# A change to a kernel

A Trainium2 kernel in raw Bass. Each change is traced through the code before it is run; then its result is given, and at the end why.

## The inputs

The reference program's inputs, by name, type and shape:

~~~text
x: float32 [64, 32, 256]
ctx_1024: float32 [64, 257, 256]
mask_Bx1xS2_ik1: int32 [64, 1, 257]
L0_xattn_Wq: float32 [256, 256]
L0_xattn_bq: float32 [256]
L0_xattn_Wk: float32 [256, 256]
L0_xattn_bk: float32 [256]
L0_xattn_Wv: float32 [256, 256]
L0_xattn_bv: float32 [256]
L0_xattn_Wo: float32 [256, 256]
L0_xattn_bo: float32 [256]
L0_xattn_g0: float32 [256]
L0_xattn_beta0: float32 [256]
L0_attn_W_q: float32 [256, 256]
L0_attn_W_k: float32 [256, 256]
L0_attn_W_v: float32 [256, 256]
L0_attn_W_b: float32 [256, 4]
L0_attn_conv_w_q: float32 [256, 4]
L0_attn_conv_w_k: float32 [256, 4]
L0_attn_conv_w_v: float32 [256, 4]
L0_attn_fir_short_w: float32 [4, 64, 3]
L0_attn_fir_long_w: float32 [4, 64, 31]
L0_attn_W_fuse1: float32 [1024, 512]
L0_attn_b_fuse1: float32 [512]
L0_attn_W_fuse2: float32 [512, 16]
L0_attn_b_fuse2: float32 [16]
L0_attn_others_log_tau: float32 [4]
L0_attn_norm_w: float32 [64]
L0_attn_W_o: float32 [256, 256]
L0_ffn_W1: float32 [8, 1024, 256]
L0_ffn_W2: float32 [8, 256, 1024]
L0_ffn_Wr: float32 [8, 256]
L1_xattn_Wq: float32 [256, 256]
L1_xattn_bq: float32 [256]
L1_xattn_Wk: float32 [256, 256]
L1_xattn_bk: float32 [256]
L1_xattn_Wv: float32 [256, 256]
L1_xattn_bv: float32 [256]
L1_xattn_Wo: float32 [256, 256]
L1_xattn_bo: float32 [256]
L1_attn_Wq: float32 [1024, 256]
L1_attn_Wk: float32 [256, 256]
L1_attn_Wv: float32 [256, 256]
L1_attn_Wo: float32 [256, 1024]
L1_attn_q_norm_w: float32 [64]
L1_attn_k_norm_w: float32 [64]
L1_ffn_gate_w: float32 [16, 256]
L1_ffn_bias_e: float32 [16]
L1_ffn_up_w: float32 [16, 128, 256]
L1_ffn_down_w: float32 [16, 256, 128]
L1_ffn_shared_up: float32 [512, 256]
L1_ffn_shared_down: float32 [256, 512]
~~~

## The kernel

This version passes the check below. Parts that the changes do not touch are left out, as marked.

~~~python
from contextlib import ExitStack
import numpy as np
import concourse.bass as bass
from concourse import mybir
F32 = mybir.dt.float32
F32R = mybir.dt.float32r
I32 = mybir.dt.int32
ALU = mybir.AluOpType
ACT = mybir.ActivationFunctionType
AX = mybir.AxisListType
P = 128
B, L, D = 64, 32, 256
DC = D // P
NK = 257
ROWS = B * L
NT = ROWS // P
NP = NT // 2
BT = P // L
NG = ROWS // 512
# ... lines 20 to 27 left out
    def up(self, by=1):
        self.raised += by
        return self.sem, by
    def at(self, n):
        return self.sem, self.held + n
class Layer:
    def __init__(self, K, tag):
        self.K, self.tag, self.ctx, self.sigs = K, tag, ExitStack(), []
# ... lines 36 to 65 left out
def cols(t, width=P):
    return slice(t * width, (t + 1) * width)
# ... lines 68 to 71 left out
def add_bias(e, out, src, bias):
    if e.engine == mybir.EngineType.Activation:
        return e.activation(out, src, ACT.Identity, bias=bias)
    return e.tensor_scalar(out, src, bias, None, ALU.add)
class RowStats:
    def __init__(self, Y, src, eps):
        self.K, self.src, self.eps = Y.K, src, eps
# ... lines 79 to 81 left out
        K = self.K
# ... lines 83 to 95 left out
        K = self.K
        e.wait_ge(*self.var.at(1))
        e.activation(K.std[:, :], K.std[:, :], ACT.Sqrt).then_inc(*self.root.up())
class NormTranspose:
    def __init__(self, Y, xnT=None, parts=None, logits=None, rows=None):
        self.K, self.xnT, self.parts, self.logits, self.rows = Y.K, xnT, parts, logits, rows
# ... lines 102 to 108 left out
    def dve(self, e):
        K = self.K
        for t in range(NT + 4):
# ... lines 112 to 125 left out
            if self.logits and 0 <= u < NT:
                _, n, dst = self.logits
# ... lines 128 to 133 left out
    def pe(self, e):
        K = self.K
        for t in range(NT + 2):
# ... lines 137 to 145 left out
            if self.logits and u >= 0:
                w, n, _ = self.logits
# ... lines 148 to 155 left out
        K = self.K
# ... lines 157 to 164 left out
class FeatureGemm:
    def __init__(self, Y, name, w, inT, finish):
        self.K, self.w, self.inT, self.finish = Y.K, w, inT, finish
        self.mm = Y.sig("pe", name)
        self.ev = [Y.sig(who, f"{name}{m}") for m, (who, _) in enumerate(finish)]
    def pe(self, e):
        for g in range(NG):
# ... lines 172 to 178 left out
    def take(self, e, who):
        for g in range(NG):
# ... lines 181 to 184 left out
    def wait_taken(self, e):
        for s in self.ev:
            e.wait_ge(*s.at(NG))
class OutputRows:
    def __init__(self, Y, name, inT, w, kc):
        self.K, self.inT, self.w, self.kc = Y.K, inT, w, kc
# ... lines 191 to 207 left out
        K.x_loaded = loaded.at(48)
# ... lines 209 to 228 left out
def cross_attention_0(K):
    I = K.ins
    with Layer(K, "a0") as Y:
# ... lines 232 to 292 left out
        with K.nc.Block() as block:
# ... lines 294 to 405 left out
            def _(e):
                for i in range(NP + 1):
# ... lines 408 to 413 left out
                    for t in range(2 * i, 2 * i + 2) if i < NP else ():
# ... lines 415 to 419 left out
                        e.activation(pr[:, s, :], sm[:, s, :], ACT.Exp, bias=neg[:, s:s + 1],
# ... lines 421 to 465 left out
TAPS, SHORT, LONG = 4, 3, 31
FIR_TAPS = [(n, sh) for sh in range(1, LONG) for n in range(4) if sh < (SHORT if n < 2 else LONG)]
def conv_tap(g, n, sh):
    return 18 * g + 6 * (n // 2) + 2 * (sh - 1) + n % 2 + 1
def delta_attention(K):
    I = K.ins
    with Layer(K, "b0") as Y:
# ... lines 473 to 478 left out
        bf1 = sb("bf1", [P, 4])
        f2 = sb("f2", [P, 4, 16])
# ... lines 481 to 491 left out
        with Layer(K, "b0a") as Z:
# ... lines 493 to 496 left out
            T = NormTranspose(Z, xnT, logits=(wb, H0, beta))
# ... lines 498 to 501 left out
            with K.nc.Block() as block:
                @block.sync
                def _(e):
# ... lines 505 to 509 left out
                    e.dma_start(bf1[:, :], I["L0_attn_b_fuse1"]).then_inc(*ld_2.up(16))
                    e.dma_start(f2[:, :, :], features(I["L0_attn_W_fuse2"])).then_inc(*ld_2.up(16))
# ... lines 512 to 516 left out
                def _(e):
# ... lines 518 to 521 left out
                    for g in range(NG):
# ... lines 523 to 528 left out
                            done.then_inc(*t_mm.up())
                    for t in range(NT):
                        s = t % 2
                        e.wait_ge(*a_sq.at(t + 1))
                        if t >= 2:
                            e.wait_ge(*v_n.at(t - 1))
                        for c in range(4):
                            done = e.matmul(K.ps[:, s, 2 * c:2 * c + 2], sq[:, s, c, :], K.headsel, start=True, stop=True)
                        done.then_inc(*t_n.up())
                @block.scalar
                def _(e):
                    N.act(e)
                    T.act(e)
                    e.wait_ge(*T.lg.at(NT))
                    e.activation(beta[:, :, :], beta[:, :, :], ACT.Sigmoid).then_inc(*a_sig.up())
                    e.wait_ge(*ld_1.at(80))
                    for g in range(NG):
                        for n in range(8):
                            if n < 6:
                                j, m = jobs[n]
                                e.wait_ge(*t_mm.at(6 * g + n + 1))
                                e.activation(cv[:, n, :], K.ps[:, n, :], ACT.Copy,
                                             scale=conv[:, j, m, TAPS - 1:TAPS]).then_inc(*a_tap.up())
                            if n >= 2:
                                j, m = jobs[n - 2]
                                dst = (qk[:, m, :], qk[:, 2 + m, :], F[:, m, :])[j]
                                e.wait_ge(*v_tap.at(conv_tap(g, n - 2, TAPS - 1)))
                                e.activation(dst[:, cols(g, 512)], cv[:, n - 2, :], ACT.Silu).then_inc(*a_silu.up())
                    e.wait_ge(*a_silu.at(6 * NG))
                    for t in range(NT):
                        if t >= 2:
                            e.wait_ge(*t_n.at(t - 1))
                        e.activation(sq[:, t % 2, :, :], qk[:, :, cols(t)], ACT.Square).then_inc(*a_sq.up())
                    e.wait_ge(*v_n.at(NT))
                    e.activation(rn[:, :, :], rn[:, :, :], ACT.Sqrt).then_inc(*a_root.up())
                @block.vector
                def _(e):
                    N.dve(e)
                    T.dve(e)
                    for g in range(NG):
                        for pair in (0, 2, 4):
                            for sh in range(1, TAPS):
                                for n in (pair, pair + 1):
                                    j, m = jobs[n]
                                    if sh == 1:
                                        e.wait_ge(*a_tap.at(6 * g + n + 1))
                                    else:
                                        e.wait_ge(*v_tap.at(conv_tap(g, n, sh - 1)))
                                    src = K.ps[:, n, :].rearrange("p (b l) -> p b l", l=L)[:, :, 0:L - sh]
                                    acc = cv[:, n, :].rearrange("p (b l) -> p b l", l=L)[:, :, sh:L]
                                    e.scalar_tensor_tensor(acc, src, conv[:, j, m, TAPS - 1 - sh:TAPS - sh], acc,
                                                           ALU.mult, ALU.add).then_inc(*v_tap.up())
                    for t in range(NT):
                        e.wait_ge(*t_n.at(t + 1))
                        e.tensor_scalar(rn[:, t, :], K.ps[:, t % 2, 0:8], 1e-6, None, ALU.add).then_inc(*v_n.up())
                    e.wait_ge(*a_root.at(1))
                    e.reciprocal(rn[:, :, :], rn[:, :, :]).then_inc(*v_inv.up())
                    e.wait_ge(*v_inv.at(1))
                    e.wait_ge(*a_sig.at(1))
                    e.tensor_tensor(ab[:, :, :], beta[:, :, :], rn[:, :, 4:8], ALU.mult).then_inc(*v_ab.up())
                    e.wait_ge(*v_ab.at(1))
                    e.tensor_tensor(cb[:, :, :], ab[:, :, :], rn[:, :, 4:8], ALU.mult)
        delta_solve(K, xnT, qk, F, fir, dr, rn, cb, ab, f2, bf1, bf2, lg, ld_2)
        mixture_gates(K, lg, gates, ltau)
        delta_mix(K, F, dr, gates, wo, nw)
def delta_solve(K, xnT, qk, F, fir, dr, rn, cb, ab, f2, bf1, bf2, lg, ld_2):
    H2 = NT // 2
    with Layer(K, "b0s") as Y:
        sb = Y.sb
        AS = sb("AS", [P, NT, 2, H0, L])
        A, M = (sb(n, [P, 2, L, L]) for n in "AM")
        step = sb("step", [P, L * L // 4])
        f1 = sb("f1", [P, 8, 512])
        hid0 = sb("hid0", [P, 4, 512])
        ld_f, d_AS, d_Mt = Y.sigs_of("dma", "f1 AS Mt")
        ld_A, d_M = ([Y.sig("dma", f"{n}{h}") for h in range(2)] for n in "AM")
        ld_Mt = [Y.sig("dma", f"Mt{h}") for h in range(2)]
        t_G, t_o, t_oT, t_h, t_lg = Y.sigs_of("pe", "G o oT h lg")
        a_fir, a_oT, a_h = Y.sigs_of("act", "fir oT h")
        v_A, v_S, v_v, v_fir, v_mul, v_M, v_o, v_lg = Y.sigs_of("dve", "A S v fir mul M o lg")
# ... lines 609 to 615 stand in the diff
            return t.unsqueeze(2).to_broadcast([P, H0, n])
        def by_bank(ap):
            return ap.rearrange("p (c b) l -> p c b l", b=2)
        def source(k, g):
            return (xnT[:, k, cols(g, 512)] if k < 2 else F[:, k, cols(g, 512)] if k < 6 else qk[:, k - 6, cols(g, 512)])
        def fir_done(n):
            return n * len(FIR_TAPS)
        pairs = K.pairs.rearrange("t (b i) w h j -> w h (t b) i j", b=BT)
        turned = K.turned.rearrange("n (h m) j i -> n m j h i", h=H0)
        with K.nc.Block() as block:
            @block.sync
            def _(e):
                e.dma_start(f1[:, :, :], features(K.ins["L0_attn_W_fuse1"])).then_inc(*ld_f.up(16))
                for half in range(2):
                    for t in range(H2 * half, H2 * half + H2):
                        e.wait_ge(*v_S.at(t + 1))
                        e.wait_ge(*v_A.at(t + 1))
                        e.dma_start(K.pairs[t], AS[:, t, :, :, :]).then_inc(*d_AS.up(16))
                    e.wait_ge(*d_AS.at(16 * H2 * (half + 1)))
                    for w, dst in enumerate((A, M)):
                        for h in range(H0):
                            e.dma_start(dst[L * h:L * h + L, half, :, :],
                                        pairs[w, h, L * half:L * half + L, :, :]).then_inc(*ld_A[half].up(16))
                for half in range(2):
                    e.wait_ge(*v_M.at((L - 1) * (half + 1)))
                    e.dma_start(K.turned[half], M[:, half, :, :]).then_inc(*d_M[half].up(16))
                    e.wait_ge(*d_M[half].at(16))
                    for t in range(H2):
                        e.dma_start(turned_M(H2 * half + t), turned[half, BT * t:BT * t + BT, :, :, :].rearrange(
                            "m j h i -> (m j) h i")).then_inc(*ld_Mt[half].up(16))
            @block.tensor
            def _(e):
                def grams(t):
                    s = t % 2
                    if t >= 2:
                        e.wait_ge(*v_v.at(t - 1))
                    for h in range(H0):
                        rows = slice(64 * (h % 2), 64 * (h % 2) + 64)
                        for b in range(BT):
                            at = slice(P * t + L * b, P * t + L * b + L)
                            out, col = K.ps[L * b:L * b + L, 2 * s + h % 2, :], L * (h // 2)
                            e.matmul(out[:, col:col + L], qk[rows, 2 + h // 2, at], qk[rows, 2 + h // 2, at],
                                     start=True, stop=True)
                            e.matmul(out[:, P + col:P + col + L], qk[rows, 2 + h // 2, at], qk[rows, h // 2, at],
                                     start=True, stop=True)
                    for c in range(DC):
                        done = e.transpose(K.ps[:, 2 * s, D + c * P:D + (c + 1) * P], F[:, c, cols(t)], K.ident[:, :])
                    done.then_inc(*t_G.up())
                def outputs(t):
                    e.wait_ge(*ld_Mt[t // H2].at(16 * H2))
                    e.wait_ge(*v_v.at(t + 1))
                    if t >= 2:
                        e.wait_ge(*v_o.at(t - 1))
                    for h in range(H0):
                        for b in range(BT):
                            rows = slice(L * b, L * b + L)
                            done = e.matmul(K.ps[rows, 4 + t % 2, DV0 * h:DV0 * h + DV0], turned_M(t)[rows, h, :],
                                            dr[rows, t, DV0 * h:DV0 * h + DV0], start=True, stop=True)
                    done.then_inc(*t_o.up())
                def turn_o(t):
                    e.wait_ge(*v_o.at(t + 1))
                    if t >= 2:
                        e.wait_ge(*a_oT.at(t - 1))
# ... lines 679 to 692 stand in the diff
                    if g >= 2:
# ... lines 694 to 725 stand in the diff
                    e.wait_ge(*t_oT.at(t + 1))
                    e.activation(qk[:, 0:2, cols(t)], K.ps[:, 6 + t % 2, 0:D].rearrange(
                        "p (c n) -> p c n", c=DC), ACT.Copy).then_inc(*a_oT.up())
                def hidden(g):
                    for m in range(4):
# ... lines 731 to 737 stand in the diff
                        e.activation(F[:, dst, cols(half, ROWS // 2)], F[:, src, cols(half, ROWS // 2)], ACT.Copy,
                                     scale=fir[:, src, at - 1:at]).then_inc(*a_fir.up())
# ... lines 740 to 749 stand in the diff
                taps = [0]
                def fir_taps(n):
                    for k in range(taps[0], min(taps[0] + n, 2 * len(FIR_TAPS))):
                        half, j = divmod(k, len(FIR_TAPS))
                        n, sh = FIR_TAPS[j]
                        if sh == 1:
                            e.wait_ge(*a_fir.at(4 * half + n + 1))
                        else:
                            e.wait_ge(*v_fir.at(fir_done(half) + FIR_TAPS.index((n, sh - 1)) + 1))
                        src, dst, at = n % 2, 2 + n, (SHORT, SHORT + LONG)[n // 2]
                        x = F[:, src, cols(half, ROWS // 2)].rearrange("p (b l) -> p b l", l=L)[:, :, 0:L - sh]
                        acc = F[:, dst, cols(half, ROWS // 2)].rearrange("p (b l) -> p b l", l=L)[:, :, sh:L]
                        e.scalar_tensor_tensor(acc, x, fir[:, src, at - 1 - sh:at - sh], acc,
                                               ALU.mult, ALU.add).then_inc(*v_fir.up())
                        taps[0] += 1
                def taken(t):
                    s = t % 2
                    banks = K.ps[:, 2 * s:2 * s + 2, :]
                    e.wait_ge(*t_G.at(t + 1))
                    e.tensor_tensor(by_bank(AS[:, t, 0, :, :]), banks[:, :, 0:2 * L].rearrange("p b (c l) -> p c b l", c=2),
                                    by_bank(by_head(cb[:, t, :], L)), ALU.mult).then_inc(*v_A.up())
                    e.tensor_tensor(by_bank(AS[:, t, 1, :, :]), banks[:, :, P:P + 2 * L].rearrange("p b (c l) -> p c b l", c=2),
                                    by_bank(K.causal.unsqueeze(1).to_broadcast([P, H0, L])), ALU.mult).then_inc(*v_S.up())
                    e.tensor_tensor(heads(dr[:, t, :]), heads(banks[:, 0, D:2 * D]), by_head(ab[:, t, :], DV0), ALU.mult).then_inc(*v_v.up())
                def solve(half, first, last):
                    if first == L - 1:
                        e.wait_ge(*ld_A[half].at(16 * 2 * H0))
                    for i in range(first, last - 1, -1):
                        n = L - i
                        done = (L - 1) * half + L - 1 - i
                        if done:
                            e.wait_ge(*v_M.at(done))
                        part = step[:, 0:i * n].rearrange("p (j r) -> p j r", j=i)
                        e.tensor_tensor(part, M[:, half, i, i:L].unsqueeze(1).to_broadcast([P, i, n]),
                                        A[:, half, i, 0:i].unsqueeze(2).to_broadcast([P, i, n]), ALU.mult).then_inc(*v_mul.up())
                        fir_taps(1)
                        e.wait_ge(*v_mul.at(done + 1))
                        e.tensor_tensor(M[:, half, 0:i, i:L], M[:, half, 0:i, i:L], part, ALU.subtract).then_inc(*v_M.up())
                def outputs(t):
                    e.wait_ge(*t_o.at(t + 1))
                    e.tensor_tensor(heads(dr[:, t, :]), heads(K.ps[:, 4 + t % 2, 0:D]), by_head(rn[:, t, 0:4], DV0),
                                    ALU.mult).then_inc(*v_o.up())
                def logits(g):
                    e.wait_ge(*t_lg.at(g + 1))
                    e.tensor_tensor(lg[:, 4 * g:4 * g + 4, :, :].rearrange("p t h g -> p t (h g)"),
                                    K.ps[:, 4 + g % 2, 256:320].rearrange("p (t g) -> p t g", t=4),
# ... lines 796 to 813 stand in the diff
def mixture_gates(K, lg, gates, ltau):
    with Layer(K, "b0g") as Y:
        raw, fl, mx, tot = (Y.sb(n, [P, NT, H0]) for n in ("raw", "fl", "mx", "tot"))
        tau = Y.sb("tau", [P, H0])
        oth = Y.sb("oth", [P, NT, H0, 3])
        a_sig, a_tau, a_exp = Y.sigs_of("act", "sig tau exp")
        v_itau, v_scl, v_max, v_sub, v_sum, v_inv, v_floor, v_pval, v_rest, v_scale = Y.sigs_of(
            "dve", "itau scl max sub sum inv floor pval rest scale")
        def over(t):
            return t[:, :, :].unsqueeze(3).to_broadcast([P, NT, H0, 3])
        with K.nc.Block() as block:
            @block.scalar
            def _(e):
                e.activation(tau[:, :], ltau[:, :], ACT.Exp).then_inc(*a_tau.up())
                e.activation(raw[:, :, :], lg[:, :, :, 3], ACT.Sigmoid).then_inc(*a_sig.up())
                e.wait_ge(*v_sub.at(1))
                e.activation(oth[:, :, :, :], oth[:, :, :, :], ACT.Exp).then_inc(*a_exp.up())
            @block.vector
            def _(e):
                e.wait_ge(*a_tau.at(1))
                e.reciprocal(tau[:, :], tau[:, :]).then_inc(*v_itau.up())
                e.wait_ge(*v_itau.at(1))
                e.tensor_tensor(oth[:, :, :, :], lg[:, :, :, 0:3],
                                tau[:, :].unsqueeze(1).unsqueeze(3).to_broadcast([P, NT, H0, 3]), ALU.mult).then_inc(*v_scl.up())
                e.wait_ge(*v_scl.at(1))
                e.tensor_reduce(mx[:, :, :], oth[:, :, :, :], AX.X, ALU.max).then_inc(*v_max.up())
                e.wait_ge(*v_max.at(1))
                e.tensor_tensor(oth[:, :, :, :], oth[:, :, :, :], over(mx), ALU.subtract).then_inc(*v_sub.up())
                e.wait_ge(*a_sig.at(1))
                e.tensor_scalar(fl[:, :, :], raw[:, :, :], 0.09, 0.9, ALU.mult, ALU.add).then_inc(*v_floor.up())
                e.wait_ge(*v_floor.at(1))
                e.tensor_tensor(raw[:, :, :], raw[:, :, :], fl[:, :, :], ALU.mult).then_inc(*v_pval.up())
                e.wait_ge(*v_pval.at(1))
                e.tensor_copy(gates[:, :, :, 3], raw[:, :, :])
                e.tensor_scalar(fl[:, :, :], raw[:, :, :], -1.0, 1.0, ALU.mult, ALU.add).then_inc(*v_rest.up())
                e.wait_ge(*a_exp.at(1))
                e.tensor_reduce(tot[:, :, :], oth[:, :, :, :], AX.X, ALU.add).then_inc(*v_sum.up())
                e.wait_ge(*v_sum.at(1))
                e.reciprocal(tot[:, :, :], tot[:, :, :]).then_inc(*v_inv.up())
                e.wait_ge(*v_inv.at(1))
                e.wait_ge(*v_rest.at(1))
                e.tensor_tensor(tot[:, :, :], tot[:, :, :], fl[:, :, :], ALU.mult).then_inc(*v_scale.up())
                e.wait_ge(*v_scale.at(1))
                e.tensor_tensor(gates[:, :, :, 0:3], oth[:, :, :, :], over(tot), ALU.mult)
def delta_mix(K, F, dr, gates, wo, nw):
    with Layer(K, "b0m") as Y:
        pm = Y.sb("pm", [P, 2, 4, D])
        ss = Y.sb("ss", [P, NT, H0])
        sq = Y.sb("sq", [P, 2, D])
        t_T, t_oT, t_o = Y.sigs_of("pe", "T oT o")
        a_sq, a_root, a_oT = Y.sigs_of("act", "sq root oT")
        v_p, v_a0, v_a1, v_ss, v_eps, v_inv, v_n, v_x = Y.sigs_of("dve", "p a0 a1 ss eps inv n x")
        p_p3 = Y.sig("pool", "p3")
        def by_head(ap):
            return ap.rearrange("p (h v) -> p h v", h=H0)
        def gate(t, g):
            return gates[:, t, :, g].unsqueeze(2).to_broadcast([P, H0, DV0])
        with K.nc.Block() as block:
            @block.tensor
            def _(e):
                for t in range(NT):
                    s = t % 2
                    if t >= 2:
                        e.wait_ge(*v_p.at(3 * (t - 1)))
                    for c in range(6):
                        done = e.transpose(K.ps[:, 2 * s + c // 4, cols(c % 4)], F[:, c, cols(t)], K.ident[:, :])
                    done.then_inc(*t_T.up())
                for t in range(NT + 1):
                    if t < NT:
                        s = t % 2
                        e.wait_ge(*v_n.at(t + 1))
                        if t >= 2:
                            e.wait_ge(*a_oT.at(t - 1))
                        for c in range(DC):
                            done = e.transpose(K.ps[:, 4 + s, cols(c)], K.xnb[:, s, cols(c)], K.ident[:, :])
                        done.then_inc(*t_oT.up())
                    if t:
                        u, s = t - 1, (t - 1) % 2
                        e.wait_ge(*a_oT.at(u + 1))
                        if u >= 2:
# ... lines 894 to 904 left out
            def _(e):
# ... lines 906 to 912 left out
                for t in range(NT):
# ... lines 914 to 917 left out
                    e.activation(K.xs[:, s, :, :], K.ps[:, 4 + s, 0:D].rearrange("p (c n) -> p c n", c=DC),
                                 ACT.Copy, scale=nw[:, 0:1]).then_inc(*a_oT.up())
# ... lines 920 to 954 left out
        self.K, self.rank, self.gt, self.eq, self.p, self.n = K, rank, gt, eq, p, n
# ... lines 956 to 962 left out
        before = self.K.before[:, 0:self.n, 0:self.n].unsqueeze(1).to_broadcast(shape)
# ... lines 964 to 969 left out
def experts_0(K):
    I = K.ins
    E, FC, H = E0, FC0, BLOCK // P
    WIDE = FC0 * D
    with Layer(K, "f0") as Y:
# ... lines 975 to 981 left out
        with Layer(K, "f0r") as Z:
# ... lines 983 to 1000 left out
            T = NormTranspose(Z, rows=xr, logits=(wr, E, rl))
# ... lines 1002 to 1151 left out
        a_xT, a_r, a_h, a_y = Y.sigs_of("act", "xT silu high y")
# ... lines 1153 to 1155 left out
        with K.nc.Block() as block:
# ... lines 1157 to 1216 left out
            def _(e):
# ... lines 1218 to 1226 left out
                def hidden(j):
                    s = j % 2
                    e.wait_ge(*v_xT.at(j + 1))
                    e.wait_ge(*v_w1.at(j + 1))
                    for q in range(4):
                        if j:
                            e.wait_ge(*a_r.at(4 * (j - 1) + q + 1))
                        for n in range(2):
                            for c in range(DC):
                                done = product3(e, K.ps[:, 2 + q, cols(n, BLOCK)], [w[:, s, c, cols(2 * q + n)] for w in w1],
                                                [x[:, s, c, :] for x in xT], c == 0, c == DC - 1)
                        done.then_inc(*t_h.up())
                def outputs(j):
                    s = j % 2
                    e.wait_ge(*v_w2.at(j + 1))
                    e.wait_ge(*v_l.at(4 * j + 4))
                    if j >= 2:
                        e.wait_ge(*a_y.at(j - 1))
                    for n in range(H):
                        for f in range(FC):
                            done = product3(e, K.ps[:, 6 + s, cols(n, D)], [x[:, s, f, cols(n)] for x in h],
                                            [w[:, s, f, :] for w in w2], f == 0, f == FC - 1)
                    done.then_inc(*t_y.up())
                turn(0)
                for j in range(BLOCKS + 1):
                    if j + 1 < BLOCKS:
                        turn(j + 1)
                    if j < BLOCKS:
                        hidden(j)
                    if j:
                        outputs(j - 1)
            @block.scalar
            def _(e):
# ... lines 1260 to 1264 left out
                def high(j, q):
# ... lines 1266 to 1268 left out
                    e.activation(h[0][:, j % 2, 2 * q:2 * q + 2, :], hr[:, q, :, :], ACT.Copy).then_inc(*a_h.up())
# ... lines 1270 to 1289 left out
            def _(e):
# ... lines 1291 to 1302 left out
                for j in range(BLOCKS):
                    if j + 1 < BLOCKS:
                        turned(j + 1)
                    for q in range(4):
                        e.wait_ge(*a_h.at(4 * j + q + 1))
# ... lines 1308 to 1319 left out
def cross_attention_1(K):
    I = K.ins
    HG, NE = 4, NK + 1
    with Layer(K, "a1") as Y:
# ... lines 1324 to 1386 left out
        with K.nc.Block() as block:
# ... lines 1388 to 1412 left out
            def _(e):
# ... lines 1414 to 1431 left out
                def outputs(b):
                    e.wait_ge(*v_M.at(b + 1))
                    for g in range(HG):
                        half = slice(64 * (g % 2), 64 * (g % 2) + 64)
                        done = e.matmul(K.ps[half, 7, L * (g // 2):L * (g // 2) + L], mo[:, b % 2, g, :], K.eye, start=True, stop=True)
                    done.then_inc(*t_O.up())
# ... lines 1438 to 1469 left out
                for b in range(B + 2):
# ... lines 1471 to 1473 left out
                    if b >= 2:
                        outputs(b - 2)
# ... lines 1476 to 1483 left out
            def _(e):
# ... lines 1485 to 1490 left out
                for b in range(B + 2):
                    if b < B:
# ... lines 1493 to 1495 left out
                        for c in range(DC):
                            e.activation(kT[:, b % 2, c, :], K.ps[:, 4 + c, 0:NK], ACT.Identity,
                                         bias=bk[:, c:c + 1]).then_inc(*a_K.up())
                    if b >= 2:
                        u = b - 2
                        e.wait_ge(*t_O.at(u + 1))
                        for c in range(DC):
                            done = e.activation(qT[:, c, cols(u, L)], K.ps[:, 7, cols(c, L)], ACT.Identity, bias=bv[:, c:c + 1])
# ... lines 1504 to 1512 left out
                    if b < B:
# ... lines 1514 to 1518 left out
                        for g in range(HG):
                            e.activation(pr[:, b % 2, g, :], K.ps[:, g, 0:NK], ACT.Exp, bias=neg[:, b % 2, g:g + 1],
# ... lines 1521 to 1589 left out
def self_attention(K):
    I = K.ins
    HQ, HT, W = 16, 20, 64
    with Layer(K, "s") as Y:
# ... lines 1594 to 1601 left out
        with Layer(K, "sq") as Z:
# ... lines 1603 to 1613 left out
            half = [slice(0, 32), slice(32, 64)]
            def banks(s):
                return K.ps[:, 3 * s:3 * s + 3, :].rearrange("p b n -> p (b n)")[:, 0:HT * W].rearrange("p (h n) -> p h n", n=W)
            with K.nc.Block() as block:
# ... lines 1618 to 1684 left out
                def _(e):
# ... lines 1686 to 1688 left out
                    for n, (lo, hi) in enumerate(((0, HQ), (HQ, HT))):
# ... lines 1690 to 1692 left out
                        for a, b in (half, half[::-1]):
# ... lines 1694 to 1697 left out
                    for t in range(NT + 1):
                        if t < NT:
# ... lines 1700 to 1704 left out
                            for a, b in (half, half[::-1]):
# ... lines 1706 to 1852 left out
def experts_1(K):
    I = K.ins
    E, G, EA = 16, 4, 20
    with Layer(K, "g") as Y:
        sb = Y.sb
        wr = sb("wr", [P, DC, E])
        bias = sb("bias", [P, E])
# ... lines 1860 to 1869 left out
        with Layer(K, "gr") as Z:
            gt, eq = (Z.sb(n, [P, NT * E * E]) for n in ("gt", "eq"))
            N = RowStats(Z, K.x, 1e-5)
            T = NormTranspose(Z, parts=(xnH, xnL), logits=(wr, E, s_))
# ... lines 1874 to 1879 left out
            with K.nc.Block() as block:
                @block.sync
                def _(e):
                    e.dma_start(wr[:, :, :], features(I["L1_ffn_gate_wT"])).then_inc(*ld_r.up(16))
                    e.dma_start(bias[:, :], I["L1_ffn_bias_e"].partition_broadcast(P)).then_inc(*ld_r.up(16))
# ... lines 1885 to 1898 left out
                def _(e):
# ... lines 1900 to 1903 left out
                    e.tensor_tensor(sc[:, :, :], s_[:, :, :], bias[:, :].unsqueeze(1).to_broadcast([P, NT, E]), ALU.add).then_inc(*v_sc.up())
# ... lines 1905 to 1936 left out
        a_r, a_s, a_h = Y.sigs_of("act", "relu square high")
        v_l, v_y = Y.sigs_of("dve", "low y")
        jobs = [(x, g) for x in range(EA) for g in range(NG)]
        with K.nc.Block() as block:
# ... lines 1941 to 1950 left out
            def _(e):
                for x in range(EA):
                    s = x % 2
                    e.wait_ge(*ld_w[s].at(32 * (x // 2 + 1)))
                    if x >= 2:
                        e.wait_ge(*t_y.at(2 * NG * (x - 1)))
# ... lines 1957 to 1960 left out
            def _(e):
                def hidden(n):
                    x, g = jobs[n]
                    e.wait_ge(*p_w.at(x + 1))
                    if n >= 4:
                        e.wait_ge(*a_r.at(n - 3))
                    for c in range(DC):
                        done = product3(e, K.ps[:, n % 4, :], [w[:, x % 2, cols(c)] for w in w1],
                                        [t[:, c, cols(g, 512)] for t in (xnH, xnL)], c == 0, c == DC - 1)
                    done.then_inc(*t_h.up())
                def outputs(n):
                    x, g = jobs[n]
                    e.wait_ge(*v_l.at(n + 1))
                    for half in range(2):
                        bank = 4 + 2 * (n % 2) + half
                        if n >= 2:
                            e.wait_ge(*v_y.at(2 * n + half - 3))
                        for t in range(2):
                            done = product3(e, K.ps[:, bank, cols(t, D)], [q[:, n % 4, cols(2 * half + t)] for q in h],
                                            [w[:, x % 2, D:2 * D] for w in w1], True, True)
                        done.then_inc(*t_y.up())
                for n in range(len(jobs) + 2):
                    if n < len(jobs):
                        hidden(n)
                    if n >= 2:
                        outputs(n - 2)
            @block.scalar
            def _(e):
                for n in range(len(jobs)):
# ... lines 1990 to 1998 left out
                    e.activation(h[0][:, n % 4, :], hr[:, n % 2, :], ACT.Copy).then_inc(*a_h.up())
            @block.vector
            def _(e):
                for n in range(len(jobs) + 2):
                    if n < len(jobs):
                        e.wait_ge(*a_h.at(n + 1))
                        e.tensor_tensor(h[1][:, n % 4, :], hr[:, n % 2, :], h[0][:, n % 4, :].bitcast(F32), ALU.subtract).then_inc(*v_l.up())
                    if n >= 2:
                        m = n - 2
                        x, g = jobs[m]
                        for half in range(2):
                            e.wait_ge(*t_y.at(2 * m + half + 1))
                            for t in range(2):
                                row = 4 * g + 2 * half + t
                                done = e.scalar_tensor_tensor(K.x[:, row, :], K.ps[:, 4 + 2 * (m % 2) + half, cols(t, D)],
# ... lines 2014 to 2018 left out
        K = Kern(nc, ctx, ins, out)
        K.x = K.sb("x", [P, NT, D])
        K.xnb = K.sb("xnb", [P, 2, D])
        K.xs = K.sb("xs", [P, 4, DC, P])
        K.bn = K.sb("bn", [P, NT, 6])
        K.mv = K.sb("mv", [P, NT, 2])
        K.std = K.sb("std", [P, NT])
        K.rstd = K.sb("rstd", [P, NT])
        K.ident = K.sb("ident", [P, P])
        K.masks = K.sb("masks", [P, MASK_COLS])
        K.before = K.sb("before", [P, 16, 16])
        K.pairs = nc.dram_tensor("pairs", (NT, P, 2, H0, L), F32, kind="Internal").ap()
        K.turned = nc.dram_tensor("turned", (2, P, L, L), F32, kind="Internal").ap()
        K.rows = nc.dram_tensor("rows", (ROWS, D), F32, kind="Internal").ap()
        K.outs = nc.dram_tensor("outs", (BLOCKS * BLOCK, D), F32, kind="Internal").ap()
        at = MASK_AT
        K.eye, K.causal, K.headsel = (K.masks[:, at[n][0]:at[n][1]] for n in ("eye", "causal", "headsel"))
        K.under, K.ones, K.steps, K.turns, K.lane, K.lanes, K.chunks = (
            K.masks[:, at[n][0]:at[n][1]] for n in ("under", "ones", "steps", "turns", "lane", "lanes", "chunks"))
        K.head16, K.diag16 = (K.masks[:, at[n][0]:at[n][1]] for n in ("head16", "diag16"))
        K.ps = ctx.enter_context(nc.psum_tensor("ps", [P, 8, 512], F32))
# ... lines 2040 to 2061 left out
    at, n = {}, 0
    for k, v in parts.items():
        at[k] = (n, n + v.shape[1])
# ... lines 2065 to 2113 left out
    up = np.concatenate([a["L1_ffn_up_w"], a["L1_ffn_shared_up"].reshape(4, P, D)], axis=0)
# ... lines 2115 to 2132 left out
~~~

## The check

Each version is built for the chip and then run in the instruction-level simulator with its race detector on. The run must end, and the outputs must be finite and agree with the reference within bounds. A version can fail by a data race, a semaphore race, a deadlock, NaN or inf, wrong values, a read of memory that it has not written, or a refusal by the build. The simulator fills memory that was never written with NaN and refuses most reads of bytes that still belong to an earlier tile. The race detector takes semaphore waits and drains, with what follows from them, as order. Queue order serves between TensorE's matmuls and transposes, except in the row-tile case below; on another engine it does not order a compute instruction's write after an earlier compute instruction's read, whatever the distance. It also counts as data races, when nothing orders them, two engines on one PSUM bank and 32-partition quadrant, reads included; two matmuls from different row tiles of one tiling mode into one bank and quadrant; and two Pool instructions in which different Q7 cores both read or both write the same 16 partitions, the cores being counted from each operand's start partition. A wait on an engine's compute instruction covers its earlier compute instructions. Most reads of SBUF or PSUM bytes last written under another tensor's name are refused, padding included.

## Change 1, to the kernel above

~~~diff
--- before.py
+++ after.py
@@ -609,7 +609,9 @@
         def turned_M(t):
             return AS[:, t, 1, :, :]
         def hid(g, m):
-            return A[:, m // 2, 16 * (m % 2):16 * (m % 2) + 16, :].rearrange("p i j -> p (i j)") if g % 2 else hid0[:, m, :]
+            if g % 2:
+                return AS[:, 4 * m:4 * m + 4, 0, :, :].rearrange("p t h l -> p t (h l)")
+            return hid0[:, m, :].rearrange("p (t n) -> p t n", t=4)
         def heads(ap):
             return ap.rearrange("p (h l) -> p h l", h=H0)
         def by_head(t, n):
@@ -679,14 +681,18 @@
                     for c in range(DC):
                         done = e.transpose(K.ps[:, 6 + t % 2, cols(c)], dr[:, t, cols(c)], K.ident[:, :])
                     done.then_inc(*t_oT.up())
-                def fuse(g):
+                def fuse_most(g):
                     e.wait_ge(*v_fir.at(fir_done(g // 2 + 1)))
-                    e.wait_ge(*a_oT.at(4 * g + 4))
                     for m in range(4):
                         if g:
                             e.wait_ge(*a_h.at(4 * g + m - 3))
-                        for k in range(8):
-                            done = e.matmul(K.ps[:, m, :], f1[:, k, cols(m)], source(k, g), start=(k == 0), stop=(k == 7))
+                        for k in range(6):
+                            e.matmul(K.ps[:, m, :], f1[:, k, cols(m)], source(k, g), start=(k == 0), stop=False)
+                def fuse_rest(g):
+                    e.wait_ge(*a_oT.at(4 * g + 4))
+                    for m in range(4):
+                        for k in range(6, 8):
+                            done = e.matmul(K.ps[:, m, :], f1[:, k, cols(m)], source(k, g), start=False, stop=(k == 7))
                         done.then_inc(*t_h.up())
                 def logits(g):
                     e.wait_ge(*a_h.at(4 * g + 4))
@@ -694,32 +700,30 @@
                         e.wait_ge(*v_lg.at(g - 1))
                     for t in range(4):
                         for k in range(4):
-                            done = e.matmul(K.ps[:, 4 + g % 2, 256 + 16 * t:256 + 16 * t + 16], hid(g, k)[:, cols(t)], f2[:, k, :],
+                            done = e.matmul(K.ps[:, 4 + g % 2, 256 + 16 * t:256 + 16 * t + 16], hid(g, k)[:, t, :], f2[:, k, :],
                                             start=(k == 0), stop=(k == 3))
                     done.then_inc(*t_lg.up())
+                def half_outputs(half):
+                    for t in range(H2 * half, H2 * half + H2 + 1):
+                        if t < H2 * half + H2:
+                            outputs(t)
+                        if t > H2 * half:
+                            turn_o(t - 1)
                 for t in range(NT):
                     grams(t)
-                for t in range(H2 + 1):
-                    if t < H2:
-                        outputs(t)
-                    if t:
-                        turn_o(t - 1)
+                e.wait_ge(*v_v.at(NT))
                 e.wait_ge(*ld_f.at(16))
+                fuse_most(0)
+                half_outputs(0)
+                fuse_rest(0)
                 e.wait_ge(*ld_2.at(96))
-                e.wait_ge(*v_v.at(NT))
-                fuse(0)
-                for t in range(H2, NT + 1):
-                    if t < NT:
-                        outputs(t)
-                    if t > H2:
-                        turn_o(t - 1)
-                fuse(1)
-                logits(0)
-                fuse(2)
-                logits(1)
-                fuse(3)
-                logits(2)
-                logits(3)
+                for g in range(1, NG):
+                    fuse_most(g)
+                    if g == 2:
+                        half_outputs(1)
+                    fuse_rest(g)
+                    logits(g - 1)
+                logits(NG - 1)
             @block.scalar
             def _(e):
                 def turned_o(t):
@@ -731,7 +735,7 @@
                         e.wait_ge(*t_h.at(4 * g + m + 1))
                         if g >= 2:
                             e.wait_ge(*t_lg.at(g - 1))
-                        e.activation(hid(g, m), K.ps[:, m, :], ACT.Gelu, bias=bf1[:, m:m + 1]).then_inc(*a_h.up())
+                        e.activation(hid(g, m), K.ps[:, m, :].rearrange("p (t n) -> p t n", t=4), ACT.Gelu, bias=bf1[:, m:m + 1]).then_inc(*a_h.up())
                 for half in range(2):
                     for n in range(4):
                         src, dst, at = n % 2, 2 + n, (SHORT, SHORT + LONG)[n // 2]
@@ -740,10 +744,10 @@
                 e.wait_ge(*ld_2.at(96))
                 for t in range(H2):
                     turned_o(t)
-                hidden(0)
-                for t in range(H2, NT):
-                    turned_o(t)
-                for g in range(1, NG):
+                for g in range(NG):
+                    if g == 2:
+                        for t in range(H2, NT):
+                            turned_o(t)
                     hidden(g)
             @block.vector
             def _(e):
@@ -796,18 +800,16 @@
                                     bf2[:, :].unsqueeze(1).to_broadcast([P, 4, 16]), ALU.add).then_inc(*v_lg.up())
                 for t in range(NT):
                     taken(t)
-                    fir_taps(2)
+                    fir_taps(2 if t < H2 else 3)
                 solve(0, L - 1, 1)
                 fir_taps(1)
                 solve(1, L - 1, 18)
                 for t in range(H2):
                     outputs(t)
                 solve(1, 17, 1)
-                fir_taps(8)
+                fir_taps(2 * len(FIR_TAPS))
                 for t in range(H2, NT):
                     outputs(t)
-                    fir_taps(2)
-                fir_taps(len(FIR_TAPS))
                 e.wait_ge(*ld_2.at(96))
                 for g in range(NG):
                     logits(g)
~~~

### Trace

1. The hunks in order.
- `hid`: odd g moves from tile `A` to `AS[:, 4m:4m+4, 0]`; both forms become [P, 4, 128].
- PE `fuse` splits into `fuse_most` (k 0..5, banks 0-3, waits `v_fir`, `a_h`) and `fuse_rest` (k 6, 7, wait `a_oT`, increment `t_h`).
- PE `logits` indexes `hid(g, k)[:, t, :]`. The PE order changes through `half_outputs`, and `v_v.at(NT)` moves earlier.
- ACT `hidden` reads its bank as [P, 4, 128].
- ACT order: turned 0..7, hidden 0, 1, turned 8..15, hidden 2, 3.
- DVE: tap counts 2 then 3 in `taken`, and all remaining taps before the second `outputs` loop.

2. Shapes of `hid`. `AS` is [P, 16, 2, H0, 32]. `A` is loaded by `dst[L * h:L * h + L...]` over 128 partitions, so H0 = 4 and (h l) = 128. Odd g gives [P, 4, 128] with a t-step of 256 elements. m = 0 takes t 0..3 and m = 3 takes t 12..15. Even g gives 512 = 4 x 128. The bank rearranged to (4, 128) matches, and column t*128+n keeps its meaning. Each `[:, t, :]` is a [128, 128] stationary operand. `AS` and `hid0` come from the same `sb` with no dtype argument. No tile is added, so space is unchanged.

3. Does ACT overwrite `AS` slot 0 while it is still needed? `taken` writes it, and the only reader is `e.dma_start(K.pairs[t], AS[:, t, :, :, :])`, 16 times. `hidden(1)` writes t 0..15 once `t_h` reaches 5..8. `fuse_rest(1)` waits `a_oT.at(8)`, which needs `t_oT` 8, then `v_o` 8. DVE issues `outputs(0..7)` after `solve(1, 31, 18)`, whose first step waits `ld_A[1].at(128)`. Sync issues those eight loads only after `d_AS.at(16 * 8 * 2)` = 256, all sixteen stores. The Trainium skill's DMA page says the full count means the data has landed, so every slot 0 read is over. That closes the WAR.

4. Slot 1 receives `turned_M` by DMA, possibly for half 1 while ACT writes slot 0. The bytes differ: slot 0 covers elements 0..127 of each t, slot 1 covers 128..255. PE `outputs(8..15)` reads slot 1 only. The old `A` could not have served here, since solve(1) may still read it; the new code leaves `A` alone. `hidden(3)` rewrites slot 0 after `t_lg.at(2)`, that is, after `logits(1)` read it. `hidden(2)` rewrites `hid0` after `t_lg.at(1)`.

5. Tap counts. `FIR_TAPS` has 2*4 + 28*2 = 64 entries, so 128 in all. `taken` gives 8*2 + 8*3 = 40; solve(0, 31, 1) adds 31, giving 71; one more gives 72; solve(1, 31, 18) adds 14, giving 86; solve(1, 17, 1) adds 17, giving 103. `fir_taps(128)` is clipped by `min` and reaches 128. Tap 64 waits `a_fir.at(5)`, which ACT raises up front with no wait on PE. Three taps together remain sound: each waits on its own n at sh-1 through `v_fir`.

6. Banks 0-3 on PE. `fuse_most(0)` overwrites the gram banks. The new early wait `v_v.at(16)` comes after DVE `taken(15)`, whose `v_v` instruction is the last of its three and covers the others. `v_fir.at(64)` covers F columns 0..1023 for g 0 and 1; g 2 and 3 wait for 128. Later taps touch columns 1024 and up, so they miss the reads of g 0 and 1.

7. Does leaving four sums open across `half_outputs` spoil them? `start=(k == 0)` opens one group in each of banks 0..3. `half_outputs` writes banks 4, 5 (outputs) and 6, 7 (`turn_o`). The skill's PSUM page limits the clear to the bank containing the output, so the bits in 0..3 survive. `fuse_rest` adds k 6, 7 with `start=False`, in the same k order. `t_h` rises only after k = 7, once per m, so hidden(g, m) at 4g+m+1 reads a complete sum. For g = 1, m = 0 `fuse_most` waits `a_h.at(1)`; for g = 3, m = 3 it waits `a_h.at(12)`: the previous ACT read of that bank.

8. Operands of `fuse_rest`. g = 0 needs `qk[:, 0:2]` columns 0..511, written by turned 0..3: `a_oT.at(4)`. g = 1: 8. g = 2: 12. g = 3: 16. The split leaves no k below 6 using them.

9. Bank 4 now carries logits(0) before the second outputs. Is bank 4 clear of DVE? `turn_o(7)` waited `v_o.at(8)`, so DVE has finished outputs 0..7 before PE issues `logits(0)`. It writes columns 256..319. `outputs(8)` writes columns 0..255, and its start clears bits, not data, so the logits stay. DVE reads them after its outputs(15). By then PE has finished outputs(15); its next write to bank 4 is `logits(2)`, which waits `v_lg.at(1)`. Bank 5: logits(1) follows `turn_o(15)` with `v_o.at(16)`, and logits(3) waits `v_lg.at(2)`. No engine pair shares a bank unguarded.

10. Row tiles: could `outputs(8)`, on 32-row tiles, conflict with a pending full-array logits(0)? The columns are disjoint and the tiling modes differ, while the rule names row tiles of one mode. Within outputs, row tile b goes only to quadrant b. Nothing there.

11. Banks 6, 7: `turn_o(8)` waits `a_oT.at(7)`, the ACT read of bank 6 for t = 6. `outputs(8)` waits `v_o.at(7)`. Both counts carry across the gap between halves.

12. Deadlock over the new order. PE `fuse_most(0)` waits for `v_fir` 64; DVE gets there at the 24th step of solve(0), fed by grams, DMA and ACT's `a_fir`, raised up front. DVE outputs 0..7 need half_outputs(0), issued next. ACT turned 0..7 follow, then hidden 0 and 1 after fuse_rest 0 and 1. PE `fuse_most(2)` waits `v_fir` 128 and `a_h` 5..8: DVE reaches 128 before outputs(8), and ACT raises 8 before turned_o(8). Then half_outputs(1) meets DVE outputs 8..15 and turned 8..15. hidden(2) needs `t_lg` 1, issued at g = 1. logits(2) needs `v_lg` 1, reached after DVE outputs(15). hidden(3) needs `t_lg` 2, issued at g = 2. The chain ends with no cycle.

13. Loads and increments: `ld_f.at(16)` precedes `fuse_most(0)`; `ld_2.at(96)` precedes the first logits, and ACT waits for it before the bias use. Each compute semaphore keeps one raising engine, with totals of `t_h` 16, `t_lg` 4, `t_oT` 16 and `a_h` 16, as the waits expect.

14. Weighing: no place leads to a fault. The riskiest new access is ACT writing `AS` slot 0 in `hidden(1)`, closed by `e.wait_ge(*d_AS.at(16 * H2 * (half + 1)))` through `ld_A[1]`, `v_o` and `a_oT`. The forecast is a pass.

Verdict before the run: it passes the check (chance of passing: 91 in 100).

### Result

The version passed the check. It also gave the right result on a Trainium2 chip.

## Why change 1 passed

A near version deadlocked:

~~~text
DeadlockException: Deadlock detected!
simulate(): machine quiescent with 25 timeline(s) still parked — deadlock:
  core 0 I-3633: parked on SemWait { wait: SyncWait { sync_type: semaphore, id: 135, ant_name: Some("dve_a0_34_inv"), wait_mode: sem_ge_imm, wait_value: Some(144), wait_reg: None }, receive_overhead_ns: 12 }
  core 0 I-3989: parked on SemWait { wait: SyncWait { sync_type: semaphore, id: 143, ant_name: Some("pe_a0_42_pv"), wait_mode: sem_ge_imm, wait_value: Some(25), wait_reg: None }, receive_overhead_ns: 8 }
[cut]
~~~

From that version to this one:

~~~diff
--- before.py
+++ after.py
@@ -808,9 +808,7 @@
                     outputs(t)
                 solve(1, 17, 1)
-                fir_taps(8)
+                fir_taps(2 * len(FIR_TAPS))
                 for t in range(H2, NT):
                     outputs(t)
-                    fir_taps(2)
-                fir_taps(2 * len(FIR_TAPS))
                 e.wait_ge(*ld_2.at(96))
                 for g in range(NG):
~~~

The change could most easily have broken in a cycle between PE and DVE. PE now issues `fuse_most(2)` ahead of `half_outputs(1)`, and it waits `v_fir.at(fir_done(g // 2 + 1))`, 128 for g = 2. DVE `outputs(8)` waits `t_o.at(9)`, which only `half_outputs(1)` can raise. All 128 taps must therefore be issued before that DVE loop.

After `solve(1, 17, 1)` the count is 16 + 24 + 31 + 1 + 14 + 17 = 103. `fir_taps(2 * len(FIR_TAPS))`, clipped by `min`, issues the last 25 there. The taps wait only on `a_fir` and `v_fir`, and neither needs the second half's outputs.

The near version had `fir_taps(8)` there, reaching 111, and left the other 17 inside and after the loop. PE waits for 128 and DVE for the ninth output. The message parks one wait at 144 and one at 25. With 16 already held on each reused semaphore these are likely 128 + 16 and 9 + 16. The names carry `a0`, so that mapping is inferred. The rule comes from the code: neither in-order queue can pass its wait. In the kernel before the change, `fuse(2)` followed all the outputs, so taps left for the loop did no harm.

The trace in hindsight. The forecast was right. Step 12 decided it: "DVE reaches 128 before outputs(8)", resting on the count of 103 and the clipped call in step 5. The cycle that the near version shows is the one it closes. Step 14 ranks the write to `AS` slot 0 as riskiest; steps 3 and 4 close it with 256 on `d_AS` and 128 on `ld_A[1]`, which recount correctly. The sums left open across `half_outputs` (step 7), the reuse of banks 4 and 5 (step 9) and the order of waits (step 12) are settled for the checker by the pass; the chip run gave the right result too. No step rested on left-out lines.

To carry over. When a matmul group that waits on another engine's running count is moved ahead of work that this other engine waits for, add up the increments issued before its blocking wait and compare the total with the awaited value.
